# A change to a kernel

A Trainium2 kernel in Tile for eight cores. Each change is traced through the code before it is run; then its result is given, and at the end why.

## The inputs

From the reference program:

~~~python
kernel_name = 'mk_flamingo_gated_d1_seqx_r8_21f7b5'
~~~

The reference program's inputs, by name, type and shape, before any split over the cores:

~~~text
x: bfloat16 [64, 64, 256]
ctx_2048: bfloat16 [64, 64, 256]
g_xattn: bfloat16 [1]
g_ffn: bfloat16 [1]
L0_xattn_Wq: bfloat16 [256, 256]
L0_xattn_Wk: bfloat16 [256, 256]
L0_xattn_Wv: bfloat16 [256, 256]
L0_ffn_w_gate: bfloat16 [1024, 256]
L0_ffn_w_up: bfloat16 [1024, 256]
L0_ffn_w_down: bfloat16 [256, 1024]
~~~

## The kernel

This version passes the check below.

~~~python
import ml_dtypes
import numpy as np
from concourse import mybir
from concourse.kernels.custom_comms.operand import get_peer_info
from concourse.libnrt import ArmIdentity
BF = mybir.dt.bfloat16
F32 = mybir.dt.float32
ALU = mybir.AluOpType
ACT = mybir.ActivationFunctionType
CORES = ("core_a", "core_b", "hbm")
N_ARMS = 128
def input_shard_spec():
    return {
        "x": (CORES, None, None),
        "ctx_2048": (CORES, None, None),
        "L0_ffn_w_gate": (CORES, None),
        "L0_ffn_w_up": (CORES, None),
        "L0_ffn_w_down": (None, CORES),
    }
def _constants():
    p = np.arange(128)
    ones8 = ((p[:, None] // 8) == (np.arange(32)[None, :] % 16)) * 0.125
    back = [(np.arange(128)[:, None] == 32 * r + (p[None, :] // 8)) for r in range(4)]
    masks = ((p[:, None] // 8) % 4) == np.arange(4)[None, :]
    return np.concatenate([ones8, masks, *back], axis=1).astype(ml_dtypes.bfloat16)
def kernel(tc, ins, outs):
    nc = tc.nc
    x_in, c_in, out = ins["x"], ins["ctx_2048"], outs[0]
    groups = [list(range(8))]
    pa_of = {ArmIdentity(k, n=N_ARMS).logical: ArmIdentity(k, n=N_ARMS).pa for k in range(N_ARMS)}
    with (
        tc.sbuf_pool(name="const", bufs=1) as cp,
        tc.sbuf_pool(name="work", bufs=1) as wp,
        tc.psum_pool(name="psB", bufs=8) as psB,
    ):
        def ps(shape, dt, name):
            return psB.tile(shape, dt, tag="B", name=name)
        wall = wp.tile([128, 8, 768], BF, name="wall")
        recv = wp.tile([128, 8, 4, 256], BF, name="recv")
        with tc.collective(replica_groups=groups, shared_outs=[wall[:], recv[:]], sems=4) as cc:
            x = wp.tile([128, 4, 256], BF, name="x")
            ctx = wp.tile([128, 4, 256], BF, name="ctx")
            wq = wp.tile([128, 2, 256], BF, name="wq")
            wkv = wp.tile([128, 2, 2, 256], BF, name="wkv")
            wgu = wp.tile([128, 2, 256], BF, name="wgu")
            wd = wp.tile([128, 2, 128], BF, name="wd")
            cons = cp.tile([128, 36 + 512], BF, name="cons")
            gg = cp.tile([128, 2], BF, name="gg")
            table = nc.inline_tensor(_constants(), name="own_consts")
            xr = x_in[:, :, :].rearrange("(t b) n d -> (b n) t d", b=2)
            cr = c_in[:, :, :].rearrange("(t b) n d -> (b n) t d", b=2)
            nc.scalar.preload_act_table_set("natural_log_exp_and_others")
            nc.sync.dma_start(x[:, 0:2, :], xr[:, 0:2, :])
            nc.scalar.dma_start(wkv[:, 0], ins["L0_xattn_Wk"][:, :].rearrange("(p two) i -> p two i", two=2))
            nc.sync.dma_start(wkv[:, 1], ins["L0_xattn_Wv"][:, :].rearrange("(p two) i -> p two i", two=2))
            nc.scalar.dma_start(ctx[:, 0:2, :], cr[:, 0:2, :])
            nc.sync.dma_start(wq[:], ins["L0_xattn_Wq"][:, :].rearrange("(o p) i -> p o i", p=128))
            nc.sync.dma_start(ctx[:, 2:4, :], cr[:, 2:4, :])
            nc.sync.dma_start(x[:, 2:4, :], xr[:, 2:4, :])
            nc.sync.dma_start(cons[:], table[:])
            nc.sync.dma_start(gg[:, 1:2], ins["g_ffn"][None, :].to_broadcast([128, 1]))
            nc.sync.dma_start(wgu[:, 0, :], ins["L0_ffn_w_gate"][:, :])
            nc.sync.dma_start(wgu[:, 1, :], ins["L0_ffn_w_up"][:, :])
            nc.sync.dma_start(wd[:], ins["L0_ffn_w_down"][:, :].rearrange("(o p) i -> p o i", p=128))
            nc.sync.dma_start(gg[:, 0:1], ins["g_xattn"][None, :].to_broadcast([128, 1]))
            zeros = cp.tile([128, 512], BF, name="zeros")
            nc.vector.memset(zeros[:], 0.0)
            ident = cp.tile([128, 128], BF, name="ident")
            nc.gpsimd.memset(ident[:], 1.0)
            nc.gpsimd.affine_select(out=ident[:], in_=ident[:], pattern=[[-1, 128]], compare_op=ALU.is_equal,
                                    fill=0.0, base=0, channel_multiplier=1)
            ident = ident[:]
            ones8 = cons[:, 0:32]
            back = [cons[:, 36 + r * 128 : 164 + r * 128] for r in range(4)]
            masks = cp.tile([128, 4], F32, name="masks")
            tg = cp.tile([128, 2], F32, name="tg")
            eps = cp.tile([128, 2], F32, name="eps")
            neghalf = cp.tile([128, 1], F32, name="neghalf")
            nc.gpsimd.memset(neghalf[:], -0.5)
            nc.gpsimd.memset(eps[:, 0:1], 1e-6)
            nc.gpsimd.memset(eps[:, 1:2], 1e-5)
            vbt = wp.tile([128, 4, 32, 9], BF, name="vb")
            nc.gpsimd.memset(vbt[:], 1.0)
            nc.gpsimd.tensor_copy(masks[:], cons[:, 32:36])
            steps = {}
            def step(f):
                steps[f.__name__.rstrip("_")] = f
                return f
            def move(eng, dst, src):
                (eng.copy if eng is nc.scalar else eng.tensor_copy)(dst, src)
            def scaled(eng, dst, src, col):
                if eng is nc.scalar:
                    eng.activation(dst, src, ACT.Copy, scale=col)
                else:
                    eng.tensor_scalar(dst, src, col, None, ALU.mult)
            def rsqrt(dst, src, e, tmp):
                nc.scalar.activation(tmp, src, ACT.Ln, bias=eps[:, e : e + 1])
                nc.scalar.activation(dst, tmp, ACT.Exp, scale=-0.5)
            def halves(h):
                return slice(h * 256, (h + 1) * 256)
            P = {}
            @step
            def fill(n):
                for i in range(n):
                    f = ps([128, 512], F32, "fill")
                    nc.tensor.matmul(f[:], zeros[:, 0:128], zeros[:], start=True, stop=True)
            st = wp.tile([128, 4, 6], F32, name="st")
            mv = wp.tile([128, 4, 2], F32, name="mv")
            rs1 = wp.tile([128, 4], F32, name="rs1")
            xn_t = wp.tile([128, 4, 256], BF, name="xn")
            @step
            def bn(h):
                for t in (h * 2, h * 2 + 1):
                    nc.vector.bn_stats(st[:, t, :], x[:, t, :])
                for t in (h * 2, h * 2 + 1):
                    nc.vector.bn_aggr(mv[:, t, :], st[:, t, :])
            @step
            def rs(h):
                hs = slice(h * 2, h * 2 + 2)
                rsqrt(rs1[:, hs], mv[:, hs, 1], 1, rs1[:, hs])
            @step
            def xn(h):
                for t in (h * 2, h * 2 + 1):
                    nc.vector.tensor_scalar(xn_t[:, t, :], x[:, t, :], mv[:, t, 0:1], rs1[:, t : t + 1], ALU.subtract, ALU.mult)
            cTt = wp.tile([128, 2, 512], BF, name="cT")
            xTt = wp.tile([128, 2, 512], BF, name="xT")
            wT = {w: wp.tile([128, 2, 256], BF, name=w + "T") for w in ("wq", "wk", "wv")}
            def transposed(key, blocks):
                P[key] = pt = ps([128, 1024], BF, key)
                for i, b in enumerate(blocks):
                    nc.tensor.transpose(pt[:, i * 128 : (i + 1) * 128], b, ident)
            def token_blocks(src, h):
                return [src[:, t, ib * 128 : (ib + 1) * 128] for ib in range(2) for t in (h * 2, h * 2 + 1)]
            def weight_blocks(src):
                return [src(ob)[:, ib * 128 : (ib + 1) * 128] for ib in range(2) for ob in range(2)]
            def untile(key, dst, eng):
                move(eng, dst, P[key][:, 0:512].rearrange("p (a b) -> p a b", a=2))
            @step
            def tc_(h):
                transposed("tc%d" % h, token_blocks(ctx, h))
            @step
            def tx(h):
                transposed("tx%d" % h, token_blocks(xn_t, h))
            @step
            def cT(h, eng):
                untile("tc%d" % h, cTt[:, :, halves(h)], eng)
            @step
            def xT(h, eng):
                untile("tx%d" % h, xTt[:, :, halves(h)], eng)
            steps["twk"] = lambda: transposed("twk", weight_blocks(lambda ob: wkv[:, ob, 0, :]))
            steps["twv"] = lambda: transposed("twv", weight_blocks(lambda ob: wkv[:, ob, 1, :]))
            steps["twq"] = lambda: transposed("twq", weight_blocks(lambda ob: wq[:, ob, :]))
            steps["wkT"] = lambda eng: untile("twk", wT["wk"][:], eng)
            steps["wvT"] = lambda eng: untile("twv", wT["wv"][:], eng)
            steps["wqT"] = lambda eng: untile("twq", wT["wq"][:], eng)
            steps["tge"] = lambda: nc.scalar.activation(tg[:], gg[:], ACT.Exp, scale=2.0)
            def gate():
                nc.vector.tensor_scalar(tg[:], tg[:], 1.0, None, ALU.add)
                nc.vector.reciprocal(tg[:], tg[:])
                nc.vector.tensor_scalar(tg[:], tg[:], -2.0, 1.0, ALU.mult, ALU.add)
            steps["tg"] = gate
            mine = wp.tile([128, 768], BF, name="mine")
            @step
            def tf():
                P["tf"] = pt = ps([128, 1024], BF, "tffn")
                for wi in range(2):
                    for ib in range(2):
                        nc.tensor.transpose(pt[:, (wi * 2 + ib) * 128 : (wi * 2 + ib + 1) * 128],
                                            wgu[:, wi, ib * 128 : (ib + 1) * 128], ident)
                for o in range(2):
                    nc.tensor.transpose(pt[:, (4 + o) * 128 : (5 + o) * 128], wd[:, o, :], ident)
            @step
            def mi(eng):
                move(eng, mine[:, 0:512], P["tf"][:, 0:512])
                scaled(eng, mine[:, 512:768], P["tf"][:, 512:768], tg[:, 1:2])
            def share_weights():
                cc.remote_dma_broadcast_einops(wall[:], mine[:], remote_sem=cc.sems[0], repeat="R p f -> S p R f")
                cc.wait_inc(cc.sems[0], 16, acquire=[wall[:]])
            steps["wall"] = share_weights
            knt = wp.tile([128, 2, 512], BF, name="kn")
            qnt = wp.tile([128, 2, 512], BF, name="qn")
            qm = wp.tile([128, 2, 4, 512], BF, name="qm")
            raw = wp.tile([128, 2, 2, 512], BF, name="raw")
            sq = wp.tile([128, 2, 2, 512], BF, name="sq")
            lnq = wp.tile([128, 2, 256], F32, name="lnq")
            rstd_t = wp.tile([128, 2, 256], BF, name="rstd")
            for c, name in enumerate("kq"):
                def proj(h, c=c):
                    P[c, h] = p = ps([128, 512], F32, "kq")
                    w, rhs = ((wT["wk"], cTt), (wT["wq"], xTt))[c]
                    for ft in range(2):
                        for ib in range(2):
                            nc.tensor.matmul(p[:, ft * 256 : (ft + 1) * 256], w[:, ib, ft * 128 : (ft + 1) * 128],
                                             rhs[:, ib, halves(h)], start=ib == 0, stop=ib == 1)
                def square(h, c=c):
                    nc.scalar.activation(sq[:, h, c, :], P[c, h][:], ACT.Square)
                def keep(h, eng, c=c):
                    move(eng, raw[:, h, c, :], P[c, h][:])
                def headsums(h, c=c):
                    if c == 0:
                        P["ss", h] = ps([128, 256], F32, "ss")
                    for ft in range(2):
                        r0 = c * 64 + ft * 32
                        nc.tensor.matmul(P["ss", h][r0 : r0 + 32, :], ones8, sq[:, h, c, ft * 256 : (ft + 1) * 256],
                                         start=True, stop=True)
                def spread(h, c=c):
                    P["rb", c, h] = rb = ps([128, 512], F32, "rb")
                    for ft in range(2):
                        nc.tensor.matmul(rb[:, ft * 256 : (ft + 1) * 256], back[c * 2 + ft], rstd_t[:, h, :],
                                         start=True, stop=True)
                def normed(h, c=c):
                    nc.vector.tensor_tensor(
                        (knt, qnt)[c][:, :, halves(h)], raw[:, h, c, :].rearrange("p (f n) -> p f n", f=2),
                        P["rb", c, h][:].rearrange("p (f n) -> p f n", f=2), ALU.mult)
                for suffix, f in zip("psrhbn", (proj, square, keep, headsums, spread, normed)):
                    steps[name + suffix] = f
            @step
            def rstd(h):
                rsqrt(rstd_t[:, h, :], P["ss", h][:], 0, lnq[:, h, :])
            @step
            def m(h, j, eng):
                scaled(eng, qm[:, :, j, halves(h)], qnt[:, :, halves(h)], masks[:, j : j + 1])
            @step
            def pv(h):
                P["pv", h] = p = ps([128, 2, 256], F32, "pv")
                wv = wT["wv"]
                for t in range(2):
                    c0 = h * 256 + t * 128
                    for ib in range(2):
                        nc.tensor.matmul(p[:, t, 0:128], cTt[:, ib, c0 : c0 + 128], wv[:, ib, 0:128],
                                         start=ib == 0, stop=ib == 1)
                    for b in range(2):
                        for ib in range(2):
                            nc.tensor.matmul(p[(1 - b) * 64 : (2 - b) * 64, t, 128:256],
                                             cTt[:, ib, c0 + b * 64 : c0 + b * 64 + 64], wv[:, ib, 128:256],
                                             start=ib == 0, stop=ib == 1)
            @step
            def vb(t, eng):
                scaled(eng, vbt[:, t, :, 0:8], P["pv", t // 2][:, t % 2, :].rearrange("p (h d) -> p h d", d=8), tg[:, 0:1])
            ex = wp.tile([128, 4, 4, 4, 2, 64], BF, name="ex")
            on = wp.tile([128, 4, 256], BF, name="on")
            x2 = wp.tile([128, 4, 256], BF, name="x2")
            rec = wp.tile([128, 4, 32], F32, name="rec")
            @step
            def S(t, g):
                P["s", t, g] = sp = ps([128, 512], F32, "s")
                for ft in range(2):
                    for b in range(2):
                        tok = slice(t * 128 + b * 64, t * 128 + b * 64 + 64)
                        r = (b + ft) % 2
                        nc.tensor.matmul(
                            sp[r * 64 : (r + 1) * 64, :].rearrange("p (j f n) -> p j f n", j=4, f=2)[:, :, ft, :],
                            knt[g * 32 : (g + 1) * 32, ft, tok], qm[g * 32 : (g + 1) * 32, ft, :, tok],
                            start=True, stop=True)
            @step
            def E(t, g):
                nc.scalar.activation(ex[:, t, g].rearrange("p j f n -> p (j f n)"), P["s", t, g][:], ACT.Exp, scale=8.0**-0.5)
            @step
            def M(t, g):
                if g == 0:
                    P["po", t] = [ps([128, 16, 9], F32, "po") for _ in range(2)]
                for j in range(4):
                    for ft in range(2):
                        i = g * 4 + j
                        for b in range(2):
                            r = (b + ft) % 2
                            rows = slice(r * 64, (r + 1) * 64)
                            nc.tensor.matmul(P["po", t][ft][b * 64 : (b + 1) * 64, i, :], ex[rows, t, g, j, ft, :],
                                             vbt[rows, t, ft * 16 + i, :], start=True, stop=True)
            @step
            def pr(t):
                for ft in range(2):
                    nc.vector.reciprocal(rec[:, t, ft * 16 : (ft + 1) * 16], P["po", t][ft][:, :, 8])
            @step
            def pn(t):
                for ft in range(2):
                    nc.vector.tensor_tensor(
                        on[:, t, ft * 128 : (ft + 1) * 128].rearrange("p (h d) -> p h d", d=8), P["po", t][ft][:, :, 0:8],
                        rec[:, t, ft * 16 : (ft + 1) * 16].unsqueeze(2).to_broadcast([128, 16, 8]), ALU.mult)
            steps["px"] = lambda t: nc.vector.tensor_tensor(x2[:, t, :], on[:, t, :], x[:, t, :], ALU.add)
            xmt = wp.tile([128, 4, 256], BF, name="xm")
            xn2 = wp.tile([128, 2, 512], BF, name="xn2")
            hid = wp.tile([128, 8, 512], BF, name="hid")
            res = wp.tile([128, 4, 256], BF, name="res")
            st2 = wp.tile([128, 4, 6], F32, name="st2")
            mv2 = wp.tile([128, 4, 2], F32, name="mv2")
            rs2 = wp.tile([128, 4], F32, name="rs2")
            act = wp.tile([128, 4, 2, 512], BF, name="act")
            steps["pb"] = lambda t: nc.vector.bn_stats(st2[:, t, :], x2[:, t, :])
            steps["pa"] = lambda t: nc.vector.bn_aggr(mv2[:, t, :], st2[:, t, :])
            steps["pe"] = lambda t: nc.vector.tensor_scalar(rs2[:, t : t + 1], mv2[:, t, 1:2], 1e-5, None, ALU.add)
            steps["pw"] = lambda t: nc.gpsimd.tensor_tensor(rs2[:, t : t + 1], rs2[:, t : t + 1], neghalf[:], ALU.pow)
            steps["xm"] = lambda t: nc.vector.tensor_scalar(
                xmt[:, t, :], x2[:, t, :], mv2[:, t, 0:1], rs2[:, t : t + 1], ALU.subtract, ALU.mult)
            @step
            def tm(t):
                P["tm", t] = pt = ps([128, 2, 128], BF, "tm")
                for ib in range(2):
                    nc.tensor.transpose(pt[:, ib, :], xmt[:, t, ib * 128 : (ib + 1) * 128], ident)
            steps["xt"] = lambda t: nc.vector.tensor_copy(xn2[:, :, t * 128 : (t + 1) * 128], P["tm", t][:])
            steps["tab"] = lambda: nc.scalar.preload_act_table_set("silu_and_others")
            for c, name in enumerate("GU"):
                def hidden(t, r, c=c):
                    P["gu", c, t, r] = p = ps([128, 512], F32, "gu")
                    for k in range(4):
                        for ib in range(2):
                            c0 = c * 256 + ib * 128
                            nc.tensor.matmul(p[:, k * 128 : (k + 1) * 128], wall[:, r * 4 + k, c0 : c0 + 128],
                                             xn2[:, ib, t * 128 : (t + 1) * 128], start=ib == 0, stop=ib == 1)
                steps[name] = hidden
            steps["L"] = lambda t, r: nc.scalar.activation(act[:, t, r, :], P["gu", 0, t, r][:], ACT.Silu)
            steps["H"] = lambda t, r: nc.vector.tensor_tensor(
                hid[:, r * 4 : r * 4 + 4, t * 128 : (t + 1) * 128], P["gu", 1, t, r][:].rearrange("p (k n) -> p k n", k=4),
                act[:, t, r, :].rearrange("p (k n) -> p k n", k=4), ALU.mult)
            @step
            def O(t):
                P["o", t] = p = ps([128, 256], F32, "pd")
                for o in range(8):
                    nc.tensor.matmul(p[:], hid[:, o, t * 128 : (t + 1) * 128], wall[:, o, 512:768], start=o == 0, stop=o == 7)
            steps["R"] = lambda t: nc.vector.tensor_tensor(res[:, t, :], P["o", t][:], x2[:, t, :], ALU.add)
            steps["send"] = lambda *tiles: send(1 + max(0, tiles[-1] - 1), list(tiles))
            orr = out[:, :, :].rearrange("(r t b) n d -> (b n) r t d", r=8, b=2)
            first = [True]
            def send(sem, tiles):
                hs = slice(tiles[0], tiles[-1] + 1)
                for arm in tc.SwitchCoreId([mybir.EngineType.Pool, mybir.EngineType.SP], n=N_ARMS):
                    rank = arm.logical % 8
                    if rank != 0:
                        peer = get_peer_info(arm.pa, pa_of[arm.logical - rank])
                        cc.remote_dma(
                            recv[:, rank, hs, :], res[:, hs, :], remote_sem=cc.sems[sem],
                            pid=peer.peer_pid, routing_id=peer.peer_routing_id, dma_engine_mask=peer.peer_dma_mask)
                    else:
                        total = sum(
                            bin(get_peer_info(pa_of[arm.logical + r], arm.pa).peer_dma_mask).count("1") for r in range(1, 8))
                        cc.wait_inc(cc.sems[sem], total, acquire=[recv[:, :, hs, :]])
                        nc.sync.dma_start(orr[:, 0, hs, :], res[:, hs, :])
                        for t in tiles:
                            nc.sync.dma_start(orr[:, 1:8, t, :], recv[:, 1:8, t, :])
            V, A = nc.vector, nc.scalar
            E = mybir.EngineType
            order = """
                fill:6 bn0 twk rs0 tc0 wkT.A xn0 cT0.A twq tc1 tx0 wqT.V bn1 twv cT1.A xT0.V rs1 wvT.V kp0 xn1 qp0 ks0
                tx1 qs0 xT1.V tge kh0 qh0 qr0.V kr0.A kp1 tg rstd0 qp1 qb0 ks1 qn0 m02.V m01.V kh1 qs1 m03.V kb0 qh1
                m00.V pv0 tf kn0 qr1.A rstd1 qb1 vb0.A vb1.A S00 E00 kr1.V S01 qn1 S03 S02 kb1 mi.V m12.V E01 kn1 E02
                S12 M00 E03 m10.V M01 S11 S10 S13 M02 m13.V M03 pr0 pv1 m11.V E11 pn0 px0 E10 vb3.V E12 E13 pb0 S23 M10
                S20 pa0 M11 S21 vb2.A S22 pe0 E20 pw0 E21 M12 M13 pr1 S31 S30 E22 pn1 E23 xm0 M20 S32 wall M21 tm0 px1
                M22 E30 pb1 E31 xt0 pa1 M23 S33 pr2 pe1 pn2 M30 G01 px2 pw1 E32 M31 G00 E33 U01 pb2 M32 tab xm1 pa2 tm1
                pe2 xt1 M33 U00 pw2 pr3 L01 G10 xm2 L00 pn3 tm2 px3 G11 xt2 pb3 pa3 pe3 L10 U10 G20 G21 U20 H01 U11 pw3
                H00 L11 xm3 tm3 O0 H10 L20 H20 xt3 H11 G30 L21 R0 U21 L30 G31 L31 H21 U30 U31 O1 H30 O2 H31 R1 send01 R2
                send2 O3 R3 send3
            """
            with tc.manual_schedule(engines={E.PE, E.Activation, E.DVE}):
                for step in order.split():
                    name, _, where = step.partition(".")
                    name, _, cols = name.partition(":")
                    head = name.rstrip("0123456789")
                    idx = [int(c) for c in name[len(head) :]]
                    args = idx + ([{"V": V, "A": A}[where]] if where else []) + ([int(cols)] if cols else [])
                    steps[head](*args)
~~~

## The check

Each version is built for the chip and then run in the instruction-level simulator with its race detector on. The run must end, and the outputs must be finite and agree with the reference within bounds. A version can fail by a data race, a semaphore race, a deadlock, NaN or inf, wrong values, a read of memory that it has not written, or a refusal by the build. The simulator fills memory that was never written with NaN and refuses most reads of bytes that still belong to an earlier tile. Tile gives a tile its slot at its first write; tiles of one tag take their slots in the order in which the code first writes them, while other ready work may be reordered; a deadlock over slots is found when the kernel is built.

## Change 1, to the kernel above

~~~diff
--- before.py
+++ after.py
@@ -21,8 +21,10 @@
     p = np.arange(128)
     ones8 = ((p[:, None] // 8) == (np.arange(32)[None, :] % 16)) * 0.125
     back = [(np.arange(128)[:, None] == 32 * r + (p[None, :] // 8)) for r in range(4)]
+    half = (p[:, None] // 64 == np.arange(128)[None, :] // 64) * 1.0
+    eye2 = (p[:, None] % 64) == np.arange(64)[None, :]
     masks = ((p[:, None] // 8) % 4) == np.arange(4)[None, :]
-    return np.concatenate([ones8, masks, *back], axis=1).astype(ml_dtypes.bfloat16)
+    return np.concatenate([ones8, masks, *back, half, eye2], axis=1).astype(ml_dtypes.bfloat16)
 def kernel(tc, ins, outs):
     nc = tc.nc
     x_in, c_in, out = ins["x"], ins["ctx_2048"], outs[0]
@@ -44,7 +46,7 @@
             wkv = wp.tile([128, 2, 2, 256], BF, name="wkv")
             wgu = wp.tile([128, 2, 256], BF, name="wgu")
             wd = wp.tile([128, 2, 128], BF, name="wd")
-            cons = cp.tile([128, 36 + 512], BF, name="cons")
+            cons = cp.tile([128, 36 + 512 + 192], BF, name="cons")
             gg = cp.tile([128, 2], BF, name="gg")
             table = nc.inline_tensor(_constants(), name="own_consts")
             xr = x_in[:, :, :].rearrange("(t b) n d -> (b n) t d", b=2)
@@ -57,12 +59,13 @@
             nc.sync.dma_start(wq[:], ins["L0_xattn_Wq"][:, :].rearrange("(o p) i -> p o i", p=128))
             nc.sync.dma_start(ctx[:, 2:4, :], cr[:, 2:4, :])
             nc.sync.dma_start(x[:, 2:4, :], xr[:, 2:4, :])
-            nc.sync.dma_start(cons[:], table[:])
+            nc.sync.dma_start(cons[:, 0:548], table[:, 0:548])
             nc.sync.dma_start(gg[:, 1:2], ins["g_ffn"][None, :].to_broadcast([128, 1]))
             nc.sync.dma_start(wgu[:, 0, :], ins["L0_ffn_w_gate"][:, :])
             nc.sync.dma_start(wgu[:, 1, :], ins["L0_ffn_w_up"][:, :])
             nc.sync.dma_start(wd[:], ins["L0_ffn_w_down"][:, :].rearrange("(o p) i -> p o i", p=128))
             nc.sync.dma_start(gg[:, 0:1], ins["g_xattn"][None, :].to_broadcast([128, 1]))
+            nc.sync.dma_start(cons[:, 548:740], table[:, 548:740])
             zeros = cp.tile([128, 512], BF, name="zeros")
             nc.vector.memset(zeros[:], 0.0)
             ident = cp.tile([128, 128], BF, name="ident")
@@ -71,14 +74,24 @@
                                     fill=0.0, base=0, channel_multiplier=1)
             ident = ident[:]
             ones8 = cons[:, 0:32]
+            batch_ones = [cons[:, 548 + b * 64 : 612 + b * 64] for b in range(2)]
+            eye2 = cons[:, 676:740]
+            ones_col = cp.tile([128, 1], BF, name="ones_col")
+            nc.gpsimd.memset(ones_col[:], 1.0)
+            ones_col = ones_col[:]
+            eps2 = cp.tile([128, 1], F32, name="eps2")
+            nc.gpsimd.memset(eps2[:], 1e-5)
             back = [cons[:, 36 + r * 128 : 164 + r * 128] for r in range(4)]
             masks = cp.tile([128, 4], F32, name="masks")
             tg = cp.tile([128, 2], F32, name="tg")
-            eps = cp.tile([128, 2], F32, name="eps")
+            eps = cp.tile([128, 1], F32, name="eps")
             neghalf = cp.tile([128, 1], F32, name="neghalf")
             nc.gpsimd.memset(neghalf[:], -0.5)
-            nc.gpsimd.memset(eps[:, 0:1], 1e-6)
-            nc.gpsimd.memset(eps[:, 1:2], 1e-5)
+            nc.gpsimd.memset(eps[0:64, :], 1e-6)
+            nc.gpsimd.memset(eps[64:128, :], 1e-11)
+            epsvar = cp.tile([128, 64], BF, name="epsvar")
+            nc.gpsimd.memset(epsvar[:], 1e-6 / 256)
+            epsvar = epsvar[:]
             vbt = wp.tile([128, 4, 32, 9], BF, name="vb")
             nc.gpsimd.memset(vbt[:], 1.0)
             nc.gpsimd.tensor_copy(masks[:], cons[:, 32:36])
@@ -94,7 +107,7 @@
                 else:
                     eng.tensor_scalar(dst, src, col, None, ALU.mult)
             def rsqrt(dst, src, e, tmp):
-                nc.scalar.activation(tmp, src, ACT.Ln, bias=eps[:, e : e + 1])
+                nc.scalar.activation(tmp, src, ACT.Ln, bias=e)
                 nc.scalar.activation(dst, tmp, ACT.Exp, scale=-0.5)
             def halves(h):
                 return slice(h * 256, (h + 1) * 256)
@@ -106,8 +119,7 @@
                     nc.tensor.matmul(f[:], zeros[:, 0:128], zeros[:], start=True, stop=True)
             st = wp.tile([128, 4, 6], F32, name="st")
             mv = wp.tile([128, 4, 2], F32, name="mv")
-            rs1 = wp.tile([128, 4], F32, name="rs1")
-            xn_t = wp.tile([128, 4, 256], BF, name="xn")
+            xc_t = wp.tile([128, 4, 256], BF, name="xc")
             @step
             def bn(h):
                 for t in (h * 2, h * 2 + 1):
@@ -115,13 +127,9 @@
                 for t in (h * 2, h * 2 + 1):
                     nc.vector.bn_aggr(mv[:, t, :], st[:, t, :])
             @step
-            def rs(h):
-                hs = slice(h * 2, h * 2 + 2)
-                rsqrt(rs1[:, hs], mv[:, hs, 1], 1, rs1[:, hs])
-            @step
             def xn(h):
                 for t in (h * 2, h * 2 + 1):
-                    nc.vector.tensor_scalar(xn_t[:, t, :], x[:, t, :], mv[:, t, 0:1], rs1[:, t : t + 1], ALU.subtract, ALU.mult)
+                    nc.vector.tensor_scalar(xc_t[:, t, :], x[:, t, :], mv[:, t, 0:1], None, ALU.subtract)
             cTt = wp.tile([128, 2, 512], BF, name="cT")
             xTt = wp.tile([128, 2, 512], BF, name="xT")
             wT = {w: wp.tile([128, 2, 256], BF, name=w + "T") for w in ("wq", "wk", "wv")}
@@ -140,13 +148,20 @@
                 transposed("tc%d" % h, token_blocks(ctx, h))
             @step
             def tx(h):
-                transposed("tx%d" % h, token_blocks(xn_t, h))
+                transposed("tx%d" % h, token_blocks(xc_t, h))
             @step
             def cT(h, eng):
                 untile("tc%d" % h, cTt[:, :, halves(h)], eng)
             @step
             def xT(h, eng):
                 untile("tx%d" % h, xTt[:, :, halves(h)], eng)
+            xsq = wp.tile([128, 2, 512], BF, name="xsq")
+            @step
+            def xq(h, eng):
+                if eng is nc.scalar:
+                    eng.activation(xsq[:, :, halves(h)], xTt[:, :, halves(h)], ACT.Square)
+                else:
+                    eng.tensor_tensor(xsq[:, :, halves(h)], xTt[:, :, halves(h)], xTt[:, :, halves(h)], ALU.mult)
             steps["twk"] = lambda: transposed("twk", weight_blocks(lambda ob: wkv[:, ob, 0, :]))
             steps["twv"] = lambda: transposed("twv", weight_blocks(lambda ob: wkv[:, ob, 1, :]))
             steps["twq"] = lambda: transposed("twq", weight_blocks(lambda ob: wq[:, ob, :]))
@@ -197,12 +212,17 @@
                 def keep(h, eng, c=c):
                     move(eng, raw[:, h, c, :], P[c, h][:])
                 def headsums(h, c=c):
-                    if c == 0:
+                    if ("ss", h) not in P:
                         P["ss", h] = ps([128, 256], F32, "ss")
+                    ss = P["ss", h]
+                    if c == 1:
+                        for ib in range(2):
+                            nc.tensor.matmul(ss[64:128, :], epsvar, xsq[:, ib, halves(h)], start=ib == 0, stop=False,
+                                             skip_group_check=True)
                     for ft in range(2):
                         r0 = c * 64 + ft * 32
-                        nc.tensor.matmul(P["ss", h][r0 : r0 + 32, :], ones8, sq[:, h, c, ft * 256 : (ft + 1) * 256],
-                                         start=True, stop=True)
+                        nc.tensor.matmul(ss[r0 : r0 + 32, :], ones8, sq[:, h, c, ft * 256 : (ft + 1) * 256],
+                                         start=c == 0, stop=True, skip_group_check=True)
                 def spread(h, c=c):
                     P["rb", c, h] = rb = ps([128, 512], F32, "rb")
                     for ft in range(2):
@@ -216,7 +236,7 @@
                     steps[name + suffix] = f
             @step
             def rstd(h):
-                rsqrt(rstd_t[:, h, :], P["ss", h][:], 0, lnq[:, h, :])
+                rsqrt(rstd_t[:, h, :], P["ss", h][:], eps[:], lnq[:, h, :])
             @step
             def m(h, j, eng):
                 scaled(eng, qm[:, :, j, halves(h)], qnt[:, :, halves(h)], masks[:, j : j + 1])
@@ -243,7 +263,9 @@
             rec = wp.tile([128, 4, 32], F32, name="rec")
             @step
             def S(t, g):
-                P["s", t, g] = sp = ps([128, 512], F32, "s")
+                P["s", t, g] = ps([128, 512], F32, "s")
+                scores_into(P["s", t, g], t, g)
+            def scores_into(sp, t, g):
                 for ft in range(2):
                     for b in range(2):
                         tok = slice(t * 128 + b * 64, t * 128 + b * 64 + 64)
@@ -251,7 +273,7 @@
                         nc.tensor.matmul(
                             sp[r * 64 : (r + 1) * 64, :].rearrange("p (j f n) -> p j f n", j=4, f=2)[:, :, ft, :],
                             knt[g * 32 : (g + 1) * 32, ft, tok], qm[g * 32 : (g + 1) * 32, ft, :, tok],
-                            start=True, stop=True)
+                            start=True, stop=True, skip_group_check=True)
             @step
             def E(t, g):
                 nc.scalar.activation(ex[:, t, g].rearrange("p j f n -> p (j f n)"), P["s", t, g][:], ACT.Exp, scale=8.0**-0.5)
@@ -259,6 +281,8 @@
             def M(t, g):
                 if g == 0:
                     P["po", t] = [ps([128, 16, 9], F32, "po") for _ in range(2)]
+                attend(t, g)
+            def attend(t, g):
                 for j in range(4):
                     for ft in range(2):
                         i = g * 4 + j
@@ -294,20 +318,24 @@
                 xmt[:, t, :], x2[:, t, :], mv2[:, t, 0:1], rs2[:, t : t + 1], ALU.subtract, ALU.mult)
             @step
             def tm(t):
-                P["tm", t] = pt = ps([128, 2, 128], BF, "tm")
+                P["tm", t] = ps([128, 2, 128], BF, "tm")
+                flip(t)
+            def flip(t):
                 for ib in range(2):
-                    nc.tensor.transpose(pt[:, ib, :], xmt[:, t, ib * 128 : (ib + 1) * 128], ident)
+                    nc.tensor.transpose(P["tm", t][:, ib, :], xmt[:, t, ib * 128 : (ib + 1) * 128], ident)
             steps["xt"] = lambda t: nc.vector.tensor_copy(xn2[:, :, t * 128 : (t + 1) * 128], P["tm", t][:])
             steps["tab"] = lambda: nc.scalar.preload_act_table_set("silu_and_others")
+            def hidden(t, r, c):
+                for k in range(4):
+                    for ib in range(2):
+                        c0 = c * 256 + ib * 128
+                        nc.tensor.matmul(P["gu", c, t, r][:, k * 128 : (k + 1) * 128], wall[:, r * 4 + k, c0 : c0 + 128],
+                                         xn2[:, ib, t * 128 : (t + 1) * 128], start=ib == 0, stop=ib == 1)
             for c, name in enumerate("GU"):
-                def hidden(t, r, c=c):
-                    P["gu", c, t, r] = p = ps([128, 512], F32, "gu")
-                    for k in range(4):
-                        for ib in range(2):
-                            c0 = c * 256 + ib * 128
-                            nc.tensor.matmul(p[:, k * 128 : (k + 1) * 128], wall[:, r * 4 + k, c0 : c0 + 128],
-                                             xn2[:, ib, t * 128 : (t + 1) * 128], start=ib == 0, stop=ib == 1)
-                steps[name] = hidden
+                def new_hidden(t, r, c=c):
+                    P["gu", c, t, r] = ps([128, 512], F32, "gu")
+                    hidden(t, r, c)
+                steps[name] = new_hidden
             steps["L"] = lambda t, r: nc.scalar.activation(act[:, t, r, :], P["gu", 0, t, r][:], ACT.Silu)
             steps["H"] = lambda t, r: nc.vector.tensor_tensor(
                 hid[:, r * 4 : r * 4 + 4, t * 128 : (t + 1) * 128], P["gu", 1, t, r][:].rearrange("p (k n) -> p k n", k=4),
@@ -319,6 +347,80 @@
                     nc.tensor.matmul(p[:], hid[:, o, t * 128 : (t + 1) * 128], wall[:, o, 512:768], start=o == 0, stop=o == 7)
             steps["R"] = lambda t: nc.vector.tensor_tensor(res[:, t, :], P["o", t][:], x2[:, t, :], ALU.add)
             steps["send"] = lambda *tiles: send(1 + max(0, tiles[-1] - 1), list(tiles))
+            out_of = wp.tile([128, 2, 128], BF, name="out_of")
+            most = wp.tile([1, 2], F32, name="low")
+            flag = wp.tile([1, 2], mybir.dt.int32, name="flag")
+            @step
+            def fg(h):
+                r = rec[:, h * 2 : h * 2 + 2, :].rearrange("p t i -> p (t i)")
+                nc.gpsimd.tensor_scalar(out_of[:, h, 0:64], r, 1e25, None, ALU.is_gt)
+                nc.gpsimd.tensor_scalar(out_of[:, h, 64:128], r, 1e-25, None, ALU.is_lt)
+            @step
+            def fp(h):
+                P["out", h] = p = ps([128, 128], F32, "outc")
+                nc.tensor.matmul(p[0:1, :], ones_col, out_of[:, h, :], start=True, stop=True)
+            @step
+            def fd(h):
+                nc.vector.tensor_reduce(most[0:1, h : h + 1], P["out", h][0:1, :], mybir.AxisListType.X, ALU.max)
+                nc.vector.tensor_scalar(flag[0:1, h : h + 1], most[0:1, h : h + 1], 0.5, None, ALU.is_gt)
+            @step
+            def fl(h):
+                P["bad", h] = nc.values_load(
+                    flag[0:1, h : h + 1], min_val=0, max_val=1,
+                    engines=(mybir.EngineType.PE, mybir.EngineType.Activation, mybir.EngineType.DVE))
+            mx = wp.tile([128, 8], F32, name="mx")
+            diag = wp.tile([128, 4, 2, 64], BF, name="diag")
+            shift = wp.tile([128, 512], F32, name="shift")
+            shifted = wp.tile([128, 512], F32, name="shifted")
+            def softmax_true_max(t, g, p0, p1):
+                rows = slice(g * 32, (g + 1) * 32)
+                for b in range(2):
+                    tok = slice(t * 128 + b * 64, t * 128 + b * 64 + 64)
+                    for j in range(4):
+                        for ft in range(2):
+                            c0 = (j * 2 + ft) * 64
+                            nc.tensor.matmul(p0[b * 64 : (b + 1) * 64, c0 : c0 + 64], qm[rows, ft, j, tok], knt[rows, ft, tok],
+                                             start=True, stop=True, skip_group_check=True)
+                nc.vector.tensor_reduce(mx[:], p0[:].rearrange("p (i m) -> p i m", i=8), mybir.AxisListType.X, ALU.max)
+                nc.vector.tensor_tensor(
+                    diag[:].rearrange("p j f n -> p (j f) n"), eye2.unsqueeze(1).to_broadcast([128, 8, 64]),
+                    mx[:].unsqueeze(2).to_broadcast([128, 8, 64]), ALU.mult)
+                for b in range(2):
+                    for ft in range(2):
+                        r = (b + ft) % 2
+                        nc.tensor.matmul(p1[r * 64 : (r + 1) * 64, :].rearrange("p (j f n) -> p j f n", j=4, f=2)[:, :, ft, :],
+                                         batch_ones[b], diag[:, :, ft, :], start=True, stop=True, skip_group_check=True)
+                nc.vector.tensor_copy(shift[:], p1[:])
+                scores_into(p0, t, g)
+                nc.vector.tensor_tensor(shifted[:], p0[:], shift[:], ALU.subtract)
+                nc.scalar.activation(ex[:, t, g].rearrange("p j f n -> p (j f n)"), shifted[:], ACT.Exp, scale=8.0**-0.5)
+            @step
+            def guard(h):
+                with tc.If(P["bad", h] > 0):
+                    p0, p1 = ps([128, 512], F32, "p0"), ps([128, 512], F32, "p1")
+                    flipped = ps([128, 2, 128], BF, "flipped")
+                    for t in (h * 2, h * 2 + 1):
+                        for g in range(4):
+                            softmax_true_max(t, g, p0, p1)
+                    for t in (h * 2, h * 2 + 1):
+                        P["po", t] = [p[:, 0:144].rearrange("p (i d) -> p i d", d=9) for p in (p0, p1)]
+                        for g in range(4):
+                            attend(t, g)
+                        for k in ("pr", "pn", "px", "pb", "pa"):
+                            steps[k](t)
+                        rsqrt(rs2[:, t : t + 1], mv2[:, t, 1:2], eps2[:], rs2[:, t : t + 1])
+                        steps["xm"](t)
+                        P["tm", t] = flipped
+                        flip(t)
+                        steps["xt"](t)
+                    nc.scalar.preload_act_table_set("silu_and_others")
+                    for t in (h * 2, h * 2 + 1):
+                        for r in range(2):
+                            for c, p in enumerate((p0, p1)):
+                                P["gu", c, t, r] = p
+                                hidden(t, r, c)
+                            steps["L"](t, r)
+                            steps["H"](t, r)
             orr = out[:, :, :].rearrange("(r t b) n d -> (b n) r t d", r=8, b=2)
             first = [True]
             def send(sem, tiles):
@@ -340,15 +442,15 @@
             V, A = nc.vector, nc.scalar
             E = mybir.EngineType
             order = """
-                fill:6 bn0 twk rs0 tc0 wkT.A xn0 cT0.A twq tc1 tx0 wqT.V bn1 twv cT1.A xT0.V rs1 wvT.V kp0 xn1 qp0 ks0
-                tx1 qs0 xT1.V tge kh0 qh0 qr0.V kr0.A kp1 tg rstd0 qp1 qb0 ks1 qn0 m02.V m01.V kh1 qs1 m03.V kb0 qh1
-                m00.V pv0 tf kn0 qr1.A rstd1 qb1 vb0.A vb1.A S00 E00 kr1.V S01 qn1 S03 S02 kb1 mi.V m12.V E01 kn1 E02
-                S12 M00 E03 m10.V M01 S11 S10 S13 M02 m13.V M03 pr0 pv1 m11.V E11 pn0 px0 E10 vb3.V E12 E13 pb0 S23 M10
-                S20 pa0 M11 S21 vb2.A S22 pe0 E20 pw0 E21 M12 M13 pr1 S31 S30 E22 pn1 E23 xm0 M20 S32 wall M21 tm0 px1
-                M22 E30 pb1 E31 xt0 pa1 M23 S33 pr2 pe1 pn2 M30 G01 px2 pw1 E32 M31 G00 E33 U01 pb2 M32 tab xm1 pa2 tm1
-                pe2 xt1 M33 U00 pw2 pr3 L01 G10 xm2 L00 pn3 tm2 px3 G11 xt2 pb3 pa3 pe3 L10 U10 G20 G21 U20 H01 U11 pw3
-                H00 L11 xm3 tm3 O0 H10 L20 H20 xt3 H11 G30 L21 R0 U21 L30 G31 L31 H21 U30 U31 O1 H30 O2 H31 R1 send01 R2
-                send2 O3 R3 send3
+                fill:6 bn0 xn0 twk tc0 twq tx0 cT0.V xT0.V bn1 wkT.A kp0 wqT.A ks0 qp0 qs0 qr0.A twv xq0.V tge kh0 tc1
+                xn1 wvT.V qh0 cT1.V rstd0 tx1 kp1 xT1.V qb0 kr0.A qp1 tg kb0 ks1 kh1 pv0 xq1.V qn0 kr1.V m01.V qs1 kn0
+                qh1 m02.A tf m00.V m03.A S00 rstd1 vb0.V E00 S01 mi.V qr1.V vb1.V S11 S02 kb1 qb1 qn1 S10 E01 S12 S13
+                S03 E02 M00 M01 M02 kn1 m13.V E10 wall m10.V m12.V E03 m11.A M03 E11 pr0 M10 pv1 E12 M11 S20 S21 pn0 M12
+                E13 vb2.V px0 E20 S22 M13 S23 S30 pb0 pr1 pa0 fg0 pn1 E21 S31 E23 S32 pe0 E22 M20 pw0 S33 E31 px1 M21
+                vb3.V E30 fp0 E32 M22 pb1 E33 xm0 pa1 M23 pe1 tm0 M30 pr2 pw1 M31 M32 xt0 pn2 G01 xm1 M33 px2 tm1 tab
+                pb2 pr3 xt1 G00 U01 pa2 fg1 G10 pn3 L00 G11 pe2 px3 fd0 pb3 pw2 L01 pa3 L10 fp1 U10 xm2 U00 pe3 fd1 L11
+                tm2 fl0 pw3 xt2 xm3 U11 G21 tm3 H10 G20 H11 xt3 U21 L21 L20 G31 U20 G30 H01 L31 H00 L30 U31 H21 guard0
+                U30 O1 H20 H31 H30 O0 fl1 R1 guard1 O3 R0 send01 O2 R3 send3 R2 send2
             """
             with tc.manual_schedule(engines={E.PE, E.Activation, E.DVE}):
                 for step in order.split():
~~~

### Trace

1. Hunks in order.
 - `_constants`: adds `half` (128 columns) and `eye2` (64); `cons` grows from 548 to 740 columns, filled by two DMAs.
 - New `batch_ones`, `eye2`, `ones_col`, `eps2`, `epsvar`; `eps` becomes one column with two partition ranges.
 - `rs`/`rs1` go; `xn` only subtracts the mean, into `xc_t`; `xq` writes `xsq`.
 - `headsums` adds `epsvar` matmuls into `ss[64:128]`.
 - `S`, `M`, `tm`, `G`/`U` are split into allocation and body.
 - New `fg`, `fp`, `fd`, `fl` and a conditional `guard`, taking tag "B" slots.
 - `order` is rewritten.

2. Constants. Widths are 32+4+512+128+64 = 740. `half` starts at 548, so `batch_ones[0]` is 548:612, `batch_ones[1]` is 612:676, and `eye2` is 676:740. The DMAs cover 0:548 and 548:740 with no gap. `ones8`, `masks` and `back` keep their offsets.

3. Does dropping `rs` change q? Formerly q = r·q', with r² = 1/(var+1e-5), and head normalisation used mean(q²)+1e-6. Dividing r out gives q'/sqrt(mean(q'²)+1e-6·var+1e-11). The matmul over `xsq` sums 256 squares in two 128-row blocks, times 1e-6/256: that is 1e-6·var. `eps[64:128]` holds 1e-11. Rows 0:64, the k rows, keep 1e-6. The algebra closes apart from bf16 rounding.

4. PSUM bits in `ss`. `kh` writes rows 0:32 and 32:64 with `start=c == 0`, true. `qh` writes 64:128 with start on ib=0, then ib=1 adds, then `ones8` adds to 64:96 and 96:128 with start false. Could a start clear another group's bits? The Trainium skill's PSUM page gives the zero region as the bank times the written quadrants. `kh` clears quadrants 0 and 1, while `qh` clears 2 and 3 before its own accumulations. PE order keeps these sequences, and M=64 at partition 64 is aligned. `("ss", h) not in P` allocates at `kh0` and `kh1`, each ahead of its `qh`. `rstd` reads all 128 rows, all written.

5. First reads in the early order. `xn0` follows `bn0`, and `tx0` follows `xn0`. `xq0.V` follows `xT0.V` and precedes `qh0`; `xq1` precedes `qh1`. `kp0` follows `cT0` and `wkT`; `qp0` follows `wqT`. `m00`..`m03` and `kn0` precede `S00`; `m10`..`m13` and `kn1` precede `S20`. `mi` follows `tg`. `vb0`..`vb3` precede `M00`, `M10`, `M20`, `M30`. No consumer comes ahead of its producer here.

6. Slots of tag "B", eight in all; does any allocation need a ninth?
 - Start: fills release at their own matmul. twk, tc0, twq, tx0 make 4, falling to 1 at `wkT`.
 - At `pv0`: k1, rbq0, q1, rbk0, ss1, pv0 = 6.
 - At `S03`: s11, s02, kb1, s10, s12, s13, s03 = 7. `E02` leaves 6, then `M00` takes two `po`: 8, exactly full. The next allocation is `M10`; before it `kn1`, `E10`, `E03`, `E11` release four, so `M10` makes 6.
 - `pv1` makes 7, `E12` leaves 6, `S20` and `S21` make 8: s13, po0 twice, po1 twice, pv1, s20, s21. `pn0` frees two before `S22`.
 - `S30`: 7. `S33`: pv1, s30, s31, s32, s33, po2 twice = 7.
 - `G10`: out0, po3 twice, g01, g00, u01, g10 = 7. `G30`: u01, u00, u21, g31, u20, g30 = 6.
 - `guard0`: only u20 and u31 are live; p0, p1 and flipped make 5. `guard1`: only o0 is live, so 4.

 The releases before the full points depend only on earlier work in the listed order. No slot cycle.

7. Late producers. `xm0`..`xm3` each follow their `pw`; `G01` follows `xt0`, `G10` follows `xt1`, `G21` follows `xt2`, `G31` follows `xt3`. `tab` follows the last unconditional Exp, `E33`, and precedes `L00`. Each `H` follows its `L` and `U`: `H30` follows `L30` and `U30`. `O1` and `O0` follow `guard0`, while `O2` and `O3` follow `guard1`. `R0` and `R1` precede `send01`; `R3` precedes `send3`, and `R2` precedes `send2`. Semaphore indices are 1, 3 and 2, distinct.

8. Flag path. `fg0` follows `pr0` and `pr1`; `fg1` follows `pr2` and `pr3`. Pool reads only `rec` in SBUF. `fp` contracts `ones_col` [128,1] with [128,128] into row 0, and `fd` reads only that written row. The two columns of `most` and `flag` are each written before `fl`. `fl0` comes after `fd0`, `fl1` after `fd1`. Registers load on PE, Activation and DVE.

9. Does the guard body use another engine, which would lack the register? `softmax_true_max`, `attend`, `flip`, `hidden` and the steps `pr pn px pb pa xm xt L H` use those three only; the Pool `pw` is replaced by `rsqrt` with `eps2`. Ordinary softmax sums give reciprocals between 1e-25 and 1e25, so the body should be skipped at run time, but it must still build.

10. Body shapes. The true-max matmul has K=32, M=64, N=64 into rows `b*64`. `mx` index j*2+ft matches `c0`. `diag` [128,4,2,64] is read per ft as 4×64 columns, matching the 256 strided outputs. `po` views take 144 of 512 columns. Each vector `tensor_tensor` has at most one PSUM input. p0 and p1 are rewritten only after their readers, in code order, which Tile tracks. One bank gets one row group g per scores pass.

11. Activation tables: the body runs Exp and Ln after `tab`, then ends with `preload_act_table_set("silu_and_others")`, so later Silu work sees the same set on either path. The Trainium skill's ScalarE page says the back end puts a load before activations that need one; how that meets a conditional is not printed.

12. Space: the additions are about 9 KiB per partition, far below the usable SBUF beside `recv` at 16 KiB and `wall` at 12 KiB.

13. Weighing. The riskiest new access is the accumulating `ss[64:128]` group; it is closed by `start=ib == 0` in the same quadrants, followed in PE order by `start=c == 0` being false. The tightest slot points reach exactly 8 and drain. Residual doubt lies in building the conditional. The forecast is a pass.

Verdict before the run: it passes the check (chance of passing: 81 in 100).

### Result

The version passed the check.

## Why change 1 passed

A near version deadlocked:

~~~text
concourse.bass_interp.DeadlockException: Deadlock detected!
Tile p0_939 (needed by I-938, BassTileConditionalBlock from kernel.py::399) is waiting for a slot of tag 'B' of pool 'psB' (bufs=8); only 5 of that tag's slots are held (by gu_881, gu_895, gu_906, gu_927, outc_843), but this control-flow block can't start until as many are free as its body uses.
If the tiles on a line above must be live at the same time, raise bufs= for their tag or give some of them another tag.
Core 0, ins I-1403, InstMatmult from kernel.py::347 deadlocked waiting for instruction I-1383, InstTensorTensor from kernel.py::340 to complete in instruction I-1403
[cut]
~~~

From that version to this one:

~~~diff
--- before.py
+++ after.py
@@ -399,4 +399,5 @@
                 with tc.If(P["bad", h] > 0):
                     p0, p1 = ps([128, 512], F32, "p0"), ps([128, 512], F32, "p1")
+                    flipped = ps([128, 2, 128], BF, "flipped")
                     for t in (h * 2, h * 2 + 1):
                         for g in range(4):
@@ -410,5 +411,5 @@
                         rsqrt(rs2[:, t : t + 1], mv2[:, t, 1:2], eps2[:], rs2[:, t : t + 1])
                         steps["xm"](t)
-                        P["tm", t] = ps([128, 2, 128], BF, "tm")
+                        P["tm", t] = flipped
                         flip(t)
                         steps["xt"](t)
@@ -442,13 +443,13 @@
             E = mybir.EngineType
             order = """
-                fill:6 twk tc0 bn0 wkT.A xn0 twq tx0 tc1 cT0.V xT0.A kp0 wqT.V bn1 ks0 qp0 twv qs0 kh0 xn1 kr0.A tx1 tge
-                xq0.V qh0 cT1.V kp1 xT1.V xq1.V rstd0 ks1 qp1 qr0.V tg qs1 qb0 kb0 wvT.A kh1 qn0 qh1 kn0 m02.A m01.V pv0
-                m00.V m03.V rstd1 S11 S00 qr1.V kr1.V qb1 E11 S01 S02 E00 qn1 S03 vb0.V S10 S12 kb1 E02 E01 m10.V E10
-                E03 tf pv1 M00 m13.A m11.V mi.V M01 S13 m12.V kn1 M02 M03 vb1.V E12 pr0 S21 S30 E13 pn0 E21 M10 px0
-                vb2.A M11 M12 M13 pb0 pr1 pa0 pe0 S23 S20 S31 E20 S22 E23 E22 S32 E30 E31 E32 pn1 M20 vb3.V M21 pw0 px1
-                M22 xm0 pb1 M23 tm0 S33 wall M30 pr2 fg0 xt0 fp0 M31 pa1 pn2 G00 pe1 pw1 M32 G01 px2 E33 M33 pb2 pa2 xm1
-                pe2 U00 pr3 tm1 pw2 U01 xt1 tab G11 pn3 G10 fg1 xm2 px3 L00 L01 pb3 tm2 fp1 U10 pa3 xt2 pe3 pw3 fd0 L11
-                U11 G20 H00 L10 G21 xm3 H10 tm3 U20 H11 xt3 U21 fl0 G30 L20 H01 guard0 O1 fd1 L21 O0 G31 L30 U30 U31 H20
-                H21 R1 R0 send01 fl1 L31 H30 H31 guard1 O3 R3 send3 O2 R2 send2
+                fill:6 bn0 xn0 twk tc0 twq tx0 cT0.V xT0.V bn1 wkT.A kp0 wqT.A ks0 qp0 qs0 qr0.A twv xq0.V tge kh0 tc1
+                xn1 wvT.V qh0 cT1.V rstd0 tx1 kp1 xT1.V qb0 kr0.A qp1 tg kb0 ks1 kh1 pv0 xq1.V qn0 kr1.V m01.V qs1 kn0
+                qh1 m02.A tf m00.V m03.A S00 rstd1 vb0.V E00 S01 mi.V qr1.V vb1.V S11 S02 kb1 qb1 qn1 S10 E01 S12 S13
+                S03 E02 M00 M01 M02 kn1 m13.V E10 wall m10.V m12.V E03 m11.A M03 E11 pr0 M10 pv1 E12 M11 S20 S21 pn0 M12
+                E13 vb2.V px0 E20 S22 M13 S23 S30 pb0 pr1 pa0 fg0 pn1 E21 S31 E23 S32 pe0 E22 M20 pw0 S33 E31 px1 M21
+                vb3.V E30 fp0 E32 M22 pb1 E33 xm0 pa1 M23 pe1 tm0 M30 pr2 pw1 M31 M32 xt0 pn2 G01 xm1 M33 px2 tm1 tab
+                pb2 pr3 xt1 G00 U01 pa2 fg1 G10 pn3 L00 G11 pe2 px3 fd0 pb3 pw2 L01 pa3 L10 fp1 U10 xm2 U00 pe3 fd1 L11
+                tm2 fl0 pw3 xt2 xm3 U11 G21 tm3 H10 G20 H11 xt3 U21 L21 L20 G31 U20 G30 H01 L31 H00 L30 U31 H21 guard0
+                U30 O1 H20 H31 H30 O0 fl1 R1 guard1 O3 R0 send01 O2 R3 send3 R2 send2
             """
             with tc.manual_schedule(engines={E.PE, E.Activation, E.DVE}):
~~~

The easiest place to break is `guard`: its `tc.If` block takes tag "B" slots as one unit. The rule comes from the message: the block "can't start until as many are free as its body uses". PE, Activation and DVE follow the written `order`, so a release listed after the guard cannot help it.

In the near version, `guard0` stood before `L21`, `L30`, `H20`, `H21` and `fd1`. That left g21, g30, u20, u21 and the second `fp` tile live, which matches the message's four `gu` tiles and `outc_843`. Three slots were free. The body wrote p0, p1 and a fresh `ps([128, 2, 128], BF, "tm")` for each of two `t`, four tiles, so it could never start.

Here `flipped` is allocated once and `P["tm", t] = flipped` reuses it, so the body needs three. The new `order` also puts `fd1`, `L21`, `L30` and `H21` before `guard0`, leaving only u20 and u31: two held, three needed, eight available. At `guard1` only o0 is held. By count, either edit alone would fit at `guard0` (5+3 or 2+4); neither was tried alone (not run).

On a chip. No chip run of this version is shown, and a pass in the simulator leaves that open.

The trace in hindsight. The forecast was right. Step 6 decided it: its live sets recount correctly, including "p0, p1 and flipped make 5" at `guard0` and 4 at `guard1`. One step is false: step 12, "about 9 KiB". The added tiles come to 8352 bytes with 32-byte padding, about 8.2 KiB, still harmless. Step 11's "ends with" is also inexact: in `guard` the `preload_act_table_set("silu_and_others")` call comes before the body's `hidden`, `L` and `H` steps, though it is still the last table set that the body asks for. Step 11 left open how table loads meet the conditional; the pass settles that the kernel builds and gives accepted values here. Whether the guarded body ran is not shown.

To carry over: where `manual_schedule` fixes the order of the engines that use a tag's tiles, and a conditional block takes slots from that shared pool tag and its body allocates no more than `bufs` tiles, count every tile its body allocates across loop trips, and add the tiles still live at that point of the written order; the sum must fit `bufs`.
